# A change to a kernel

A Trainium2 kernel in raw Bass for eight cores. Each change is traced through the code before it is run; then its result is given, and at the end why.

## The inputs

From the reference program:

~~~python
kernel_name = 'mk_adj_resnorm_d1_adj_r2_4d41e1'
_drawn_inputs = setup_inputs
def setup_inputs(seed: int=0):
    np.random.seed(seed)
    _w = jnp.asarray
    def _rec_inputs():
        import jax
        import jax.numpy as jnp
        _gk = jax.random.key(seed)
        x = -0.003407 + 1.001 * jax.random.normal(jax.random.fold_in(_gk, 1), (64, 128, 64), jnp.float32)
        _w = (1.0 + jnp.arange(128, dtype=jnp.float32)) ** (-0.5)
        _w = _w / _w.mean()
        _pij = jnp.clip(0.125 * _w[:, None] * _w[None, :], 0.0, 1.0)
        _a = jax.random.uniform(jax.random.fold_in(_gk, 2), (64, 128, 128)) < _pij
        _a = jnp.logical_or(_a, jnp.swapaxes(_a, -1, -2))
        _a = jnp.logical_or(_a, jnp.eye(128, dtype=bool))
        _af = _a.astype(jnp.float32)
        _af = _af * jax.random.uniform(jax.random.fold_in(_gk, 3), (64, 128, 128), jnp.float32, 0.05, 0.999994)
        adj = _af
        return (x, adj)
    x, adj = _rec_inputs()
    def _L0_gnn_setup():
        import jax, jax.numpy as jnp
        import numpy as np
        B, N, F_IN, H = (4, 256, 64, 128)
        key = jax.random.key(seed)
        ks = jax.random.split(key, 14)
        s = lambda fan_in: 1.0 / np.sqrt(fan_in)
        inp = {'x': jax.random.normal(ks[0], (B, N, F_IN), dtype=jnp.float32), 'adj': jax.random.uniform(ks[1], (B, N, N), dtype=jnp.float32), 'skip_conn': 0, 'W_e1': jax.random.uniform(ks[2], (2 * F_IN, H), minval=-s(2 * F_IN), maxval=s(2 * F_IN)), 'b_e1': jax.random.uniform(ks[3], (H,), minval=-s(2 * F_IN), maxval=s(2 * F_IN)), 'W_e2': jax.random.uniform(ks[4], (H, H), minval=-s(H), maxval=s(H)), 'b_e2': jax.random.uniform(ks[5], (H,), minval=-s(H), maxval=s(H)), 'W_n1': jax.random.uniform(ks[6], (H, H), minval=-s(H), maxval=s(H)), 'b_n1': jax.random.uniform(ks[7], (H,), minval=-s(H), maxval=s(H)), 'W_n2': jax.random.uniform(ks[8], (H, H), minval=-s(H), maxval=s(H)), 'b_n2': jax.random.uniform(ks[9], (H,), minval=-s(H), maxval=s(H)), 'W_out': jax.random.uniform(ks[10], (F_IN + H, F_IN), minval=-s(F_IN + H), maxval=s(F_IN + H)), 'b_out': jax.random.uniform(ks[11], (F_IN + H,), minval=-s(F_IN + H), maxval=s(F_IN + H))[:F_IN]}
        return inp
    _L0_gnn_all = _L0_gnn_setup()
    _L0_gnn_in = {k: v for k, v in _L0_gnn_all.items() if k in ('W_e1', 'b_e1', 'W_e2', 'b_e2', 'W_n1', 'b_n1', 'W_n2', 'b_n2', 'W_out', 'b_out')}
    del _L0_gnn_all
    return {'x': x, 'adj': adj, 'L0_gnn_W_e1': _L0_gnn_in['W_e1'], 'L0_gnn_b_e1': _L0_gnn_in['b_e1'], 'L0_gnn_W_e2': _L0_gnn_in['W_e2'], 'L0_gnn_b_e2': _L0_gnn_in['b_e2'], 'L0_gnn_W_n1': _L0_gnn_in['W_n1'], 'L0_gnn_b_n1': _L0_gnn_in['b_n1'], 'L0_gnn_W_n2': _L0_gnn_in['W_n2'], 'L0_gnn_b_n2': _L0_gnn_in['b_n2'], 'L0_gnn_W_out': _L0_gnn_in['W_out'], 'L0_gnn_b_out': _L0_gnn_in['b_out']}
def setup_inputs(seed=0):
    import zlib
    import numpy as np
    out = dict(_drawn_inputs(seed))
    spreads = {}
    factors = {'L0_gnn_b_e1': 4.353, 'L0_gnn_b_n1': 8.0, 'L0_gnn_b_n2': 3.846}
    for name, (base, spread) in spreads.items():
        noise = np.random.default_rng([zlib.crc32(name.encode()), seed]).standard_normal(out[name].shape)
        drawn = base * np.exp(spread * noise) if base else spread * noise
        out[name] = jnp.asarray(drawn.astype(out[name].dtype))
    for name, factor in factors.items():
        out[name] = (out[name] * factor).astype(out[name].dtype)
    return out
~~~

## The kernel

This version passes the check below.

~~~python
from contextlib import ExitStack
import concourse.bass as bass
from concourse import mybir
ALU = mybir.AluOpType
ACT = mybir.ActivationFunctionType
F32 = mybir.dt.float32
BF16 = mybir.dt.bfloat16
CORES = 8
TJ = 8
BANK = 512
Z_RING = 3
Y_RING = 5
P_RING = 4
A_RING = 12
CHUNK = 2
FIRST_TILES = 8
COUPLES, LATE_COUPLES, END_COUPLES, MORE_FROM, END = 3, 4, 2, 4, 2
POOL_REST = 4
FIRST_Y = 4
DVE_FIRST, ACT_FIRST = (0, 1, 4, 5), (2, 3, 6, 7)
LATE = 2
RELU_LEAD = (3, 4, 5, 6, 7, 7)
WARM_FIRST, WARM_NEXT = 8, 7
DMA = 16
LN_EPS = 1e-5
GROUPS = ((0, 1), (2, 3), (4, 5), (6,), (7,))
PARTS = ((1, 3), (3, 5), (5, 7), (7, 8))
PE_VU, PE_ROWS = (8, 29, 52, 84), 21
ACT_VU, ACT_ROWS = ((0, 4), (1, 7), (3, 3), (5, 3)), (1, 3)
PACK_CHUNK, X_CHUNK, NAT_CHUNK = 9, (11, 21, 36), (16, 32, 48, 56, 60)
ADD_EYE = 15
PE_NODE = (6, 10, 13)
ACT_BIAS, ACT_PREP, ACT_NODE, ACT_ROOT = (0, 6), (2, 1), (3, 5), 6
DVE_NORM = (29, 30, 30, 31, 31)
def build_gnn(nc, x_ones, adj_t, adj_n, adj_first, pack, edge_pack, node_pack, out_pack, out):
    K, B, N = x_ones.shape
    F = K - 1
    H = edge_pack.shape[0]
    TILES = N // TJ
    PAIRS = TILES // 2
    ALL = TILES * B
    CHUNKS = ALL // CHUNK
    HALF = BANK // N
    assert N == 128 and H == 128 and TJ == 2 * HALF and TILES % CHUNK == 0 and FIRST_TILES % CHUNK == 0
    assert sum(GROUPS, ()) == tuple(range(B)) and all(len(g) <= 2 for g in GROUPS)
    with ExitStack() as ctx:
        def sb(name, shape, dt=F32):
            return ctx.enter_context(nc.sbuf_tensor(name, shape, dt))
        def ps(name, shape):
            return ctx.enter_context(nc.psum_tensor(name, shape, F32))
        def sem(name):
            return ctx.enter_context(nc.semaphore(name))
        first_pack = sb("first_pack", [K, 2 * H + N])
        w_v, w_u = first_pack[:, 0:H], first_pack[:, H:2 * H]
        first_x = first_pack[:, 2 * H:2 * H + N]
        edge_sb = sb("edge_sb", [H, H + 1])
        w_e2, b_e2 = edge_sb[:, 0:H], edge_sb[:, H:H + 1]
        node_sb = sb("node_sb", [H, 2 * H + F + 2])
        w_n1, w_n2 = node_sb[:, 0:H], node_sb[:, H:2 * H]
        w_out_h = node_sb[:, 2 * H:2 * H + F]
        b_n1, b_n2 = node_sb[:, 2 * H + F:2 * H + F + 1], node_sb[:, 2 * H + F + 1:2 * H + F + 2]
        out_sb = sb("out_sb", [K, 2 * F])
        w_out_x, eye = out_sb[:, 0:F], out_sb[:, F:2 * F]
        neg_b_e2 = sb("neg_b_e2", [H, 1])
        mean_x = sb("mean_x", [K, 1])
        mean_h = sb("mean_h", [H, 1])
        spare_x = sb("spare_x", [K, F])
        spare_h = sb("spare_h", [H, F])
        x_sb = sb("x_sb", [K, B, N])
        adj_nat = sb("adj_nat", [N, B, N])
        adj_wide = sb("adj_wide", [H, A_RING, CHUNK, TJ, N])
        first_vu = sb("first_vu", [H, 2, N])
        vu = sb("vu", [H, len(PARTS), 2, 2, N])
        b_wide = sb("b_wide", [H, N])
        b_rows = sb("b_rows", [N, H])
        agg = sb("agg", [H, B, N])
        y_ring = sb("y_ring", [H, Y_RING, 2 * TJ, N])
        prod = sb("prod", [H, P_RING, TJ, N])
        node1 = sb("node1", [H, 2 * N])
        node2 = sb("node2", [H, 2 * N])
        squares = sb("squares", [N, 2, F])
        total = sb("total", [N, 2])
        var4 = sb("var4", [N, 2])
        inv2 = sb("inv2", [N, 2])
        std = sb("std", [N, 2])
        rstd = sb("rstd", [N, 2])
        quarter_eps = sb("quarter_eps", [N, 1])
        y_out = sb("y_out", [N, 2, 2, F])
        root_in = sb("root_in", [N, 1])
        zeros = sb("zeros", [H, 2 * N], BF16)
        z_ps = ps("z_ps", [H, Z_RING, TJ, N])
        act_bank = ps("act_bank", [H, BANK])
        first_ps = act_bank[:, 0:2 * N]
        first_sums = act_bank[:, 2 * N:4 * N].rearrange("p (s n) -> p s n", s=2)
        node_bank = ps("node_bank", [H, BANK])
        first_pack_in = sem("first_pack_in")
        edge_pack_in = sem("edge_pack_in")
        node_pack_in = sem("node_pack_in")
        out_pack_in = sem("out_pack_in")
        x_in = [sem(f"x_in_{part}") for part in range(len(PARTS))]
        adj_nat_in = [sem(f"adj_nat_in_{g}") for g in range(len(GROUPS))]
        neg_b_set = sem("neg_b_set")
        x0_in = sem("x0_in")
        root_in_set = sem("root_in_set")
        zeros_set = sem("zeros_set")
        eps_set = sem("eps_set")
        tile_in = [sem(f"tile_in_{t}") for t in range(FIRST_TILES)]
        adj_in = [sem(f"adj_in_{s}") for s in range(A_RING)]
        vu_done = sem("vu_done")
        first_saved = sem("first_saved")
        vu_saved = sem("vu_saved")
        rows_mm = sem("rows_mm")
        rows_saved = sem("rows_saved")
        b_wide_set = sem("b_wide_set")
        first_y_dve = sem("first_y_dve")
        first_y_act = sem("first_y_act")
        y_sum = sem("y_sum")
        y_ready = sem("y_ready")
        z_ready = sem("z_ready")
        z_free = sem("z_free")
        first_summed = sem("first_summed")
        first_saved_of = sem("first_saved_of")
        rest_set = sem("rest_set")
        eye_added = sem("eye_added")
        means_done = sem("means_done")
        out_weights_set = sem("out_weights_set")
        node_mm = sem("node_mm")
        node_act = sem("node_act")
        squared = sem("squared")
        root_done = sem("root_done")
        norm_step = sem("norm_step")
        stored = [sem(f"stored_{s}") for s in range(2)]
        NORM = len(DVE_NORM)
        LAST = len(GROUPS) - 1
        ends = {group[-1] + 1: g for g, group in enumerate(GROUPS)}
        def couples(tile):
            if tile >= ALL - END:
                return END_COUPLES
            return LATE_COUPLES if tile >= ALL - TILES + MORE_FROM else COUPLES
        def paired(tile, n):
            return n % 2 == 0 and n // 2 < couples(tile)
        def pieces(b):
            if b < B - 1:
                return [(0, TILES, COUPLES)]
            return [(0, MORE_FROM, COUPLES), (MORE_FROM, TILES - END, LATE_COUPLES)]
        def of_couples(a, piece, which):
            lo, hi, many = piece
            return a.rearrange("p (t q two) -> p t q two", q=TJ // 2, two=2)[:, lo:hi, 0:many, which]
        def relu_lead(pair):
            return min(RELU_LEAD[pair] if pair < len(RELU_LEAD) else pair + 2, PAIRS * B - 1)
        def z_of(tile):
            return z_ps[:, tile % Z_RING]
        def rows(a):
            return a.rearrange("p j i -> p (j i)")
        def node_ps(g):
            return (act_bank if g == LAST else node_bank)[:, 0:2 * N]
        def dev_ps(g):
            if g == LAST:
                return z_of(ALL)[:, HALF, 0:2 * F]
            return node_bank[:, 2 * N:2 * N + 2 * F]
        def std2(g):
            if g == LAST:
                return z_of(ALL)[:, HALF + 1, 0:2]
            return node_bank[:, 2 * N + 2 * F:2 * N + 2 * F + 2]
        def freed(tile, half):
            return 2 * tile + half + 1
        def v_of(b):
            return vu[:, (b - 1) // 2, 0, (b - 1) % 2, :] if b else first_vu[:, 0, :]
        def u_of(b):
            return vu[:, (b - 1) // 2, 1, (b - 1) % 2, :] if b else first_vu[:, 1, :]
        def flat(a):
            return a.rearrange("p b n -> p (b n)")
        block = ctx.enter_context(nc.Block())
        @block.sync
        def _(sp):
            def first_tile(t):
                dst = adj_wide[:, t // CHUNK, t % CHUNK].rearrange("p j i -> p (j i)")
                sp.dma_start(dst, adj_first[t]).then_inc(tile_in[t], DMA)
            def x_part(part):
                some = slice(*PARTS[part])
                sp.dma_start(x_sb[:, some], x_ones[:, some]).then_inc(x_in[part], DMA)
            def nat_part(g):
                some = slice(GROUPS[g][0], GROUPS[g][-1] + 1)
                sp.dma_start(adj_nat[:, some], adj_n[:, some]).then_inc(adj_nat_in[g], DMA)
            def adj_chunk(c):
                if c >= A_RING:
                    sp.wait_ge(z_free, freed((c - A_RING) * CHUNK + CHUNK - 1, 1))
                b, q = divmod(c, TILES // CHUNK)
                src = adj_t[b, q * CHUNK * TJ:(q + 1) * CHUNK * TJ, :].rearrange("j i -> (j i)")
                sp.dma_start(adj_wide[:, c % A_RING].rearrange("p t j i -> p (t j i)"),
                             src.partition_broadcast(H)).then_inc(adj_in[c % A_RING], DMA)
            def store(g):
                first, size = GROUPS[g][0], len(GROUPS[g])
                sp.wait_ge(norm_step, NORM * (g + 1))
                sp.dma_start(out[first:first + size].rearrange("b n f -> n b f"), y_out[:, g % 2, 0:size, :]
                             ).then_inc(stored[g % 2], DMA)
            sp.dma_start(first_pack[:], pack).then_inc(first_pack_in, DMA)
            sp.dma_start(edge_sb[:], edge_pack).then_inc(edge_pack_in, DMA)
            for t in range(FIRST_TILES):
                first_tile(t)
                if t == 5:
                    sp.dma_start(x_sb[:, 0:1], x_ones[:, 0:1]).then_inc(x0_in, DMA)
                    x_part(0)
            for c in range(FIRST_TILES // CHUNK, CHUNKS):
                adj_chunk(c)
                if c in X_CHUNK:
                    x_part(X_CHUNK.index(c) + 1)
                if c in NAT_CHUNK:
                    nat_part(NAT_CHUNK.index(c))
                if c == PACK_CHUNK:
                    sp.dma_start(node_sb[:], node_pack).then_inc(node_pack_in, DMA)
                    sp.dma_start(out_sb[:], out_pack).then_inc(out_pack_in, DMA)
                if c == 40:
                    store(0)
                if c == 56:
                    store(1)
            for g in range(2, LAST + 1):
                store(g)
            sp.wait_ge(stored[0], DMA * (LAST // 2 + 1))
            sp.wait_ge(stored[1], DMA * ((LAST + 1) // 2))
        @block.gpsimd
        def _(pool):
            def rest(b):
                pool.wait_ge(first_saved_of, b + 1)
                for piece in pieces(b):
                    first, second = of_couples(agg[:, b, :], piece, 0), of_couples(agg[:, b, :], piece, 1)
                    ins = nc.gpsimd.tensor_tensor(second, second, first, ALU.subtract)
                ins.then_inc(rest_set, 1)
            for pair in range(FIRST_Y // 2, PAIRS * B):
                b, p = divmod(pair, PAIRS)
                if pair == FIRST_Y // 2:
                    pool.wait_ge(first_saved, 1)
                if b and p == 0:
                    pool.wait_ge(vu_saved, (b + 1) // 2)
                if pair >= Y_RING:
                    pool.wait_ge(z_ready, 4 * (pair - Y_RING + 1))
                lo, at = max(0, FIRST_Y - 2 * pair) * TJ, p * 2 * TJ
                y = y_ring[:, pair % Y_RING, lo:, :]
                shape = [H, 2 * TJ - lo, N]
                each_v = v_of(b).unsqueeze(1).broadcast_to(shape)
                each_u = u_of(b)[:, at + lo:at + 2 * TJ].unsqueeze(2).broadcast_to(shape)
                nc.gpsimd.tensor_tensor(y, each_v, each_u, ALU.add).then_inc(y_sum, 1)
                if b and p == POOL_REST:
                    rest(b - 1)
                if pair == ADD_EYE:
                    pool.wait_ge(out_pack_in, DMA)
                    nc.gpsimd.tensor_tensor(w_out_x, w_out_x, eye, ALU.add).then_inc(eye_added, 1)
            rest(B - 1)
            pool.wait_ge(first_summed, ALL)
            pool.wait_ge(z_free, freed(ALL - 1, 0))
            piece = (TILES - END, TILES, END_COUPLES)
            first, second = of_couples(agg[:, B - 1, :], piece, 0), of_couples(agg[:, B - 1, :], piece, 1)
            nc.gpsimd.tensor_tensor(second, second, first, ALU.subtract).then_inc(rest_set, 1)
        @block.scalar
        def _(act):
            act.wait_ge(root_in_set, 1)
            nc.scalar.activation(root_in[:], root_in[:], ACT.Sqrt)
            def first_y(tile, nodes):
                for n in nodes:
                    j = tile * TJ + n
                    ins = nc.scalar.activation(y_ring[:, tile // 2, tile % 2 * TJ + n, :], first_vu[:, 0, :],
                                               ACT.Relu, bias=first_vu[:, 1, j:j + 1])
                    if n % HALF == HALF - 1:
                        ins.then_inc(first_y_act, 1)
            def save_vu(part):
                lo, hi = PARTS[part]
                act.wait_ge(vu_done, part + 2)
                src = node_bank[:].rearrange("p (s b n) -> p s b n", s=2, b=2)[:, :, 0:hi - lo, :]
                nc.scalar.activation(vu[:, part, :, 0:hi - lo, :], src, ACT.Copy).then_inc(vu_saved, 1)
            def save_rows():
                act.wait_ge(rows_mm, 1)
                nc.scalar.activation(b_rows[:], node_bank[:, 0:H], ACT.Copy).then_inc(rows_saved, 1)
            def relu_y(pair):
                act.wait_ge(y_sum, pair + 1 - FIRST_Y // 2)
                slot = y_ring[:, pair % Y_RING, max(0, FIRST_Y - 2 * pair) * TJ:, :]
                nc.scalar.activation(slot, slot, ACT.Relu).then_inc(y_ready, 1)
            def sum_firsts(tile):
                b, t = divmod(tile, TILES)
                for n in range(0, 2 * couples(tile), 2):
                    if n % HALF == 0:
                        act.wait_ge(z_free, freed(tile, n // HALF))
                    p = prod[:, tile % P_RING, n, :]
                    to = (agg if tile >= ALL - END else first_sums)[:, b if tile >= ALL - END else b % 2,
                                                                    t * TJ + n:t * TJ + n + 1]
                    ins = nc.scalar.activation(p, p, ACT.Copy, accum_out=to)
                ins.then_inc(first_summed, 1)
            def save_firsts(b):
                act.wait_ge(first_summed, TILES * b + pieces(b)[-1][1])
                for piece in pieces(b):
                    ins = nc.scalar.activation(of_couples(agg[:, b, :], piece, 0),
                                               of_couples(first_sums[:, b % 2, :], piece, 0), ACT.Copy)
                ins.then_inc(first_saved_of, 1)
            def spread_bias():
                act.wait_ge(zeros_set, 1)
                act.wait_ge(edge_pack_in, DMA)
                nc.scalar.activation(b_wide[:], zeros[:, 0:N], ACT.Identity, bias=b_e2).then_inc(b_wide_set, 1)
            def prepare():
                act.wait_ge(node_pack_in, DMA)
                nc.scalar.activation(spare_h[:], w_out_h, ACT.Copy, scale=-1.0 / F, accum_out=mean_h[:]
                                     ).then_inc(means_done, 1)
                act.wait_ge(eye_added, 1)
                nc.scalar.activation(spare_x[:], w_out_x, ACT.Copy, scale=-1.0 / F, accum_out=mean_x[:]
                                     ).then_inc(means_done, 1)
                act.wait_ge(means_done, 2)
                nc.scalar.activation(w_out_h, w_out_h, ACT.Identity, bias=mean_h[:]).then_inc(out_weights_set, 1)
                nc.scalar.activation(w_out_x, w_out_x, ACT.Identity, bias=mean_x[:]).then_inc(out_weights_set, 1)
            def node_relu(g, layer):
                dst, bias = ((node1, b_n1), (node2, b_n2))[layer]
                cols = len(GROUPS[g]) * N
                act.wait_ge(node_mm, 3 * g + layer + 1)
                nc.scalar.activation(dst[:, 0:cols], node_ps(g)[:, 0:cols], ACT.Relu, bias=bias
                                     ).then_inc(node_act, 1)
            def root(g):
                size = len(GROUPS[g])
                act.wait_ge(node_mm, 3 * g + 3)
                if g:
                    act.wait_ge(norm_step, NORM * g)
                for k in range(size):
                    ins = nc.scalar.activation(squares[:, k, :], dev_ps(g)[:, k * F:(k + 1) * F], ACT.Square,
                                               accum_out=total[:, k:k + 1])
                ins.then_inc(squared, 1)
                act.wait_ge(squared, g + 1)
                act.wait_ge(eps_set, 1)
                nc.scalar.activation(std2(g)[:, 0:size], total[:, 0:size], ACT.Sqrt, bias=quarter_eps[:],
                                     scale=0.25 / F).then_inc(root_done, 1)
            act.wait_ge(vu_done, 1)
            nc.scalar.activation(first_vu[:].rearrange("p s n -> p (s n)"), first_ps, ACT.Copy
                                 ).then_inc(first_saved, 1)
            act.wait_ge(first_saved, 1)
            first_y(0, ACT_FIRST)
            first_y(1, ACT_FIRST)
            first_y(2, range(TJ))
            relu_y(FIRST_Y // 2)
            for b in range(B):
                for p in range(PAIRS):
                    pair = PAIRS * b + p
                    for n in range(relu_lead(pair - 1) + 1 if pair else FIRST_Y // 2 + 1, relu_lead(pair) + 1):
                        relu_y(n)
                    if b and p == 0:
                        save_firsts(b - 1)
                    if b in ends and p in ACT_NODE:
                        node_relu(ends[b], ACT_NODE.index(p))
                    if b in ends and p == ACT_ROOT and ends[b] < LAST - 1:
                        root(ends[b])
                    if (b, p) in ACT_VU:
                        save_vu(ACT_VU.index((b, p)))
                    if (b, p) == ACT_ROWS:
                        save_rows()
                    if (b, p) == ACT_BIAS:
                        spread_bias()
                    if (b, p) == ACT_PREP:
                        prepare()
                    for tile in (2 * pair, 2 * pair + 1):
                        if tile == ALL - END:
                            save_firsts(B - 1)
                        sum_firsts(tile)
            node_relu(LAST, 0)
            root(LAST - 1)
            node_relu(LAST, 1)
            root(LAST)
        @block.vector
        def _(dve):
            nc.vector.memset(zeros[:], 0.0).then_inc(zeros_set, 1)
            nc.vector.memset(root_in[:], 1.0).then_inc(root_in_set, 1)
            nc.vector.memset(quarter_eps[:], 0.25 * LN_EPS).then_inc(eps_set, 1)
            dve.wait_ge(first_saved, 1)
            for tile, nodes in ((0, DVE_FIRST), (1, DVE_FIRST), (3, range(TJ))):
                for n in nodes:
                    j = tile * TJ + n
                    ins = nc.vector.tensor_scalar(y_ring[:, tile // 2, tile % 2 * TJ + n, :], first_ps[:, 0:N],
                                                  first_vu[:, 1, j:j + 1], 0.0, ALU.add, ALU.max)
                    if n % HALF == HALF - 1 or n % HALF == 1 and nodes == DVE_FIRST:
                        ins.then_inc(first_y_dve, 1)
            dve.wait_ge(edge_pack_in, DMA)
            nc.vector.tensor_scalar(neg_b_e2[:], b_e2, -1.0, None, ALU.mult).then_inc(neg_b_set, 1)
            dve.wait_ge(neg_b_set, 1)
            def adj_landed(tile):
                c = tile // CHUNK
                if tile < FIRST_TILES:
                    dve.wait_ge(tile_in[tile], DMA)
                elif tile % CHUNK == 0:
                    dve.wait_ge(adj_in[c % A_RING], DMA * (c // A_RING + (c % A_RING >= FIRST_TILES // CHUNK)))
            def adj_of(tile):
                return adj_wide[:, tile // CHUNK % A_RING, tile % CHUNK]
            def edges(tile, half):
                b, t = divmod(tile, TILES)
                dve.wait_ge(z_ready, 2 * tile + half + 1)
                if half == 0 and tile >= P_RING:
                    dve.wait_ge(first_summed, tile - P_RING + 1)
                for n in range(half * HALF, (half + 1) * HALF):
                    if tile == ALL - 1 and n == TJ - LATE:
                        dve.wait_ge(z_ready, 2 * ALL + 1)
                    if n % 2 and paired(tile, n - 1):
                        continue
                    last = n + paired(tile, n)
                    e = z_of(tile)[:, n:last + 1, :]
                    if tile == ALL - 1 and n >= TJ - LATE:
                        e = z_of(ALL)[:, n - TJ + LATE:last + 1 - TJ + LATE, :]
                    ins = nc.vector.scalar_tensor_tensor(
                        out=prod[:, tile % P_RING, n:last + 1, :] if paired(tile, n) else e, in0=e, scalar=neg_b_e2[:],
                        in1=adj_of(tile)[:, n:last + 1, :], op0=ALU.max, op1=ALU.mult,
                        accum_out=agg[:, b, t * TJ + last:t * TJ + last + 1])
                ins.then_inc(z_free, 1)
            def norm(g, step):
                size = len(GROUPS[g])
                if step == 0:
                    dve.wait_ge(squared, g + 1)
                    for k in range(size):
                        ins = nc.vector.tensor_scalar(var4[:, k:k + 1], total[:, k:k + 1], 0.25 / F, 0.25 * LN_EPS,
                                                      ALU.mult, ALU.add)
                if step == 1:
                    dve.wait_ge(root_done, g + 1)
                    ins = nc.vector.reciprocal(inv2[:, 0:size], std2(g)[:, 0:size])
                if step == 2:
                    dve.wait_ge(norm_step, NORM * g + 2)
                    for k in range(size):
                        ins = nc.vector.scalar_tensor_tensor(
                            out=std[:, k:k + 1], in0=var4[:, k:k + 1], scalar=inv2[:, k:k + 1],
                            in1=std2(g)[:, k:k + 1], op0=ALU.mult, op1=ALU.add)
                if step == 3:
                    dve.wait_ge(norm_step, NORM * g + 3)
                    ins = nc.vector.reciprocal(rstd[:, 0:size], std[:, 0:size])
                if step == 4:
                    dve.wait_ge(norm_step, NORM * g + 4)
                    if g >= 2:
                        dve.wait_ge(stored[g % 2], DMA * (g // 2))
                    for k in range(size):
                        ins = nc.vector.tensor_scalar(y_out[:, g % 2, k, :], dev_ps(g)[:, k * F:(k + 1) * F],
                                                      rstd[:, k:k + 1], None, ALU.mult)
                ins.then_inc(norm_step, 1)
            for b in range(B):
                for t in range(TILES):
                    tile = TILES * b + t
                    adj_landed(tile)
                    for half in range(2):
                        edges(tile, half)
                        for step, at in enumerate(DVE_NORM):
                            if b in ends and ends[b] < LAST - 1 and at == 2 * t + half:
                                norm(ends[b], step)
            for g in (LAST - 1, LAST):
                for step in range(NORM):
                    norm(g, step)
        @block.tensor
        def _(pe):
            def first_products():
                pe.wait_ge(first_pack_in, DMA)
                nc.tensor.matmul(first_ps[:, 0:N], w_v, first_x, start=True, stop=True)
                nc.tensor.matmul(first_ps[:, N:2 * N], w_u, first_x, start=True, stop=True).then_inc(vu_done, 1)
            def vu_products(part):
                lo, hi = PARTS[part]
                pe.wait_ge(x_in[part], DMA)
                if part == 1:
                    pe.wait_ge(rows_saved, 1)
                if part > 1:
                    pe.wait_ge(norm_step, NORM * (part - 1))
                for side, w in enumerate((w_v, w_u)):
                    ins = nc.tensor.matmul(node_bank[:, side * 2 * N:(side * 2 + hi - lo) * N], w,
                                           flat(x_sb[:, lo:hi]), start=True, stop=True)
                ins.then_inc(vu_done, 1)
            def bias_rows():
                pe.wait_ge(vu_saved, 1)
                pe.wait_ge(node_pack_in, DMA)
                pe.wait_ge(b_wide_set, 1)
                nc.tensor.matmul(node_bank[:, 0:H], b_wide[:], w_n1, start=True, stop=True).then_inc(rows_mm, 1)
            def z_half(tile, half):
                pair = tile // 2
                if tile < FIRST_Y:
                    if tile != 2:
                        pe.wait_ge(first_y_dve, 2 * min(tile, 2) + half + 1)
                    if tile != 3:
                        pe.wait_ge(first_y_act, 2 * tile + half + 1)
                elif half == 0 and tile % 2 == 0:
                    pe.wait_ge(y_ready, pair + 1 - FIRST_Y // 2)
                if tile >= Z_RING:
                    pe.wait_ge(z_free, freed(tile - Z_RING, half))
                at = tile % 2 * TJ + half * HALF
                y = y_ring[:, pair % Y_RING, at:at + HALF, :]
                z = z_of(tile)[:, half * HALF:(half + 1) * HALF, :]
                if tile < ALL - 1 or half == 0:
                    nc.tensor.matmul(rows(z), w_e2, rows(y), start=True, stop=True).then_inc(z_ready, 1)
                else:
                    early = HALF - LATE
                    nc.tensor.matmul(rows(z[:, 0:early]), w_e2, rows(y[:, 0:early]), start=True, stop=True
                                     ).then_inc(z_ready, 1)
                    pe.wait_ge(z_free, freed(ALL - Z_RING, 0))
                    nc.tensor.matmul(rows(z_of(ALL)[:, 0:LATE]), w_e2, rows(y[:, early:]), start=True, stop=True
                                     ).then_inc(z_ready, 1)
            def out_x_product(g, k, b):
                nc.tensor.matmul(dev_ps(g)[:, k * F:(k + 1) * F], x_sb[:, b, :], w_out_x, start=True, stop=False)
            def node_product(g, layer):
                first, size = GROUPS[g][0], len(GROUPS[g])
                cols = size * N
                if layer == 0:
                    pe.wait_ge(adj_nat_in[g], DMA)
                    if g == 0:
                        pe.wait_ge(x0_in, DMA)
                    if g < LAST:
                        pe.wait_ge(vu_saved, min(g + 2, len(PARTS)))
                    if g == 0:
                        pe.wait_ge(node_pack_in, DMA)
                    elif g < LAST:
                        pe.wait_ge(norm_step, NORM * g)
                    else:
                        pe.wait_ge(z_free, freed(ALL - Z_RING, 1))
                        for k, b in enumerate(GROUPS[g]):
                            out_x_product(g, k, b)
                        pe.wait_ge(first_saved_of, B)
                    nc.tensor.matmul(node_ps(g)[:, 0:cols], b_rows[:], flat(adj_nat[:, first:first + size]), start=True,
                                     stop=False)
                    pe.wait_ge(z_free, freed(TILES * (GROUPS[g][-1] + 1) - 1, 1))
                    pe.wait_ge(rest_set, GROUPS[g][-1] + 1 + (g == LAST))
                    nc.tensor.matmul(node_ps(g)[:, 0:cols], w_n1, flat(agg[:, first:first + size]), start=False,
                                     stop=True).then_inc(node_mm, 1)
                if layer == 1:
                    pe.wait_ge(node_act, 2 * g + 1)
                    nc.tensor.matmul(node_ps(g)[:, 0:cols], w_n2, node1[:, 0:cols], start=True, stop=True
                                     ).then_inc(node_mm, 1)
                if layer == 2:
                    if g == 0:
                        pe.wait_ge(out_weights_set, 2)
                    pe.wait_ge(node_act, 2 * g + 2)
                    for k, b in enumerate(GROUPS[g]):
                        if g < LAST:
                            out_x_product(g, k, b)
                        mm = nc.tensor.matmul(dev_ps(g)[:, k * F:(k + 1) * F], node2[:, k * N:(k + 1) * N], w_out_h, start=False, stop=True)
                    mm.then_inc(node_mm, 1)
            def keep_busy(times):
                for _ in range(times):
                    nc.tensor.matmul(rows(z_ps[:, 0, 0:2, :]), zeros[:, 0:H], zeros[:], start=True, stop=True)
            pe.wait_ge(zeros_set, 1)
            keep_busy(WARM_FIRST)
            first_products()
            keep_busy(WARM_NEXT)
            pe.wait_ge(edge_pack_in, DMA)
            for b in range(B):
                for t in range(TILES):
                    tile = TILES * b + t
                    for half in range(2):
                        z_half(tile, half)
                    if tile in PE_VU:
                        vu_products(PE_VU.index(tile))
                    if tile == PE_ROWS:
                        bias_rows()
                    if b in ends and t in PE_NODE:
                        node_product(ends[b], PE_NODE.index(t))
            for layer in range(3):
                node_product(LAST, layer)
def kernel(x, adj, L0_gnn_W_e1, L0_gnn_b_e1, L0_gnn_W_e2, L0_gnn_b_e2, L0_gnn_W_n1, L0_gnn_b_n1,
           L0_gnn_W_n2, L0_gnn_b_n2, L0_gnn_W_out, L0_gnn_b_out):
    import numpy as np
    import concourse.bacc as bacc
    from concourse.bass_utils import run_bass_kernel_spmd
    def laid(a):
        return np.ascontiguousarray(a)
    def column(a):
        return laid(np.asarray(a).reshape(-1, 1))
    def row(a):
        return laid(np.asarray(a).reshape(1, -1))
    x, adj = np.asarray(x), np.asarray(adj)
    features, hidden = x.shape[2], np.asarray(L0_gnn_W_e2).shape[0]
    x_t, adj_t, adj_n = x.transpose(2, 0, 1), adj.transpose(0, 2, 1), adj.transpose(1, 0, 2)
    x_ones = np.concatenate([x_t, np.ones((1,) + x_t.shape[1:], x.dtype)])
    w_e1 = np.asarray(L0_gnn_W_e1)
    for_v = np.concatenate([w_e1[features:], np.zeros((1, hidden), w_e1.dtype)])
    for_u = np.concatenate([w_e1[:features], row(L0_gnn_b_e1)])
    edge_pack = np.concatenate([np.asarray(L0_gnn_W_e2), column(L0_gnn_b_e2)], axis=1)
    w_out, b_out = np.asarray(L0_gnn_W_out), row(L0_gnn_b_out)
    node_pack = np.concatenate([np.asarray(L0_gnn_W_n1), np.asarray(L0_gnn_W_n2), w_out[features:],
                                column(L0_gnn_b_n1), column(L0_gnn_b_n2)], axis=1)
    eye = np.concatenate([np.eye(features, dtype=x.dtype), np.zeros((1, features), x.dtype)])
    out_pack = np.concatenate([np.concatenate([w_out[:features], b_out]), eye], axis=1)
    weights = {"edge_pack": laid(edge_pack), "node_pack": laid(node_pack), "out_pack": laid(out_pack)}
    per_core = x.shape[0] // CORES
    in_maps = []
    for core in range(CORES):
        mine = slice(core * per_core, (core + 1) * per_core)
        pack = np.concatenate([for_v, for_u, x_ones[:, core * per_core]], axis=1)
        adj_rows = adj_t[core * per_core, 0:FIRST_TILES * TJ].reshape(FIRST_TILES, 1, -1)
        adj_first = np.broadcast_to(adj_rows, (FIRST_TILES, hidden, adj_rows.shape[2]))
        in_maps.append({"x_ones": laid(x_ones[:, mine]), "adj_t": laid(adj_t[mine]), "adj_n": laid(adj_n[:, mine]),
                        "adj_first": laid(adj_first), "pack": laid(pack), **weights})
    nc = bacc.Bacc("TRN2", target_bir_lowering=False, num_devices=1)
    args = [nc.dram_tensor(name, a.shape, mybir.dt.from_np(a.dtype), kind="ExternalInput").ap()
            for name, a in in_maps[0].items()]
    out = nc.dram_tensor("out", (per_core,) + x.shape[1:], F32, kind="ExternalOutput").ap()
    build_gnn(nc, *args, out)
    result = run_bass_kernel_spmd(nc, in_maps, core_ids=list(range(CORES)))
    return np.concatenate([core["out"] for core in result.results], axis=0)
~~~

## The check

Each version is built for the chip and then run in the instruction-level simulator with its race detector on. The run must end, and the outputs must be finite and agree with the reference within bounds. A version can fail by a data race, a semaphore race, a deadlock, NaN or inf, wrong values, a read of memory that it has not written, or a refusal by the build. The simulator fills memory that was never written with NaN and refuses most reads of bytes that still belong to an earlier tile. The race detector takes semaphore waits and drains, with what follows from them, as order. Queue order serves between TensorE's matmuls and transposes, except in the row-tile case below; on another engine it does not order a compute instruction's write after an earlier compute instruction's read, whatever the distance. It also counts as data races, when nothing orders them, two engines on one PSUM bank and 32-partition quadrant, reads included; two matmuls from different row tiles of one tiling mode into one bank and quadrant; and two Pool instructions in which different Q7 cores both read or both write the same 16 partitions, the cores being counted from each operand's start partition. A wait on an engine's compute instruction covers its earlier compute instructions. Most reads of SBUF or PSUM bytes last written under another tensor's name are refused, padding included.

## Change 1, to the kernel above

~~~diff
--- before.py
+++ after.py
@@ -25,14 +25,14 @@
 LN_EPS = 1e-5
 GROUPS = ((0, 1), (2, 3), (4, 5), (6,), (7,))
 PARTS = ((1, 3), (3, 5), (5, 7), (7, 8))
-PE_VU, PE_ROWS = (8, 29, 52, 84), 21
-ACT_VU, ACT_ROWS = ((0, 4), (1, 7), (3, 3), (5, 3)), (1, 3)
+PE_VU, PE_ROWS = (6, 29, 52, 84), 21
+ACT_VU, ACT_ROWS = ((0, 2), (1, 7), (3, 3), (5, 3)), (1, 3)
 PACK_CHUNK, X_CHUNK, NAT_CHUNK = 9, (11, 21, 36), (16, 32, 48, 56, 60)
 ADD_EYE = 15
 PE_NODE = (6, 10, 13)
 ACT_BIAS, ACT_PREP, ACT_NODE, ACT_ROOT = (0, 6), (2, 1), (3, 5), 6
 DVE_NORM = (29, 30, 30, 31, 31)
-def build_gnn(nc, x_ones, adj_t, adj_n, adj_first, pack, edge_pack, node_pack, out_pack, out):
+def build_gnn(nc, x_ones, x_two, w_two, adj_t, adj_n, adj_first, pack, edge_pack, node_pack, out_pack, out):
     K, B, N = x_ones.shape
     F = K - 1
     H = edge_pack.shape[0]
@@ -53,8 +53,11 @@
         first_pack = sb("first_pack", [K, 2 * H + N])
         w_v, w_u = first_pack[:, 0:H], first_pack[:, H:2 * H]
         first_x = first_pack[:, 2 * H:2 * H + N]
-        edge_sb = sb("edge_sb", [H, H + 1])
-        w_e2, b_e2 = edge_sb[:, 0:H], edge_sb[:, H:H + 1]
+        edge_sb = sb("edge_sb", [H, H + 2])
+        w_e2, b_e2, b_e1 = edge_sb[:, 0:H], edge_sb[:, H:H + 1], edge_sb[:, H + 1:H + 2]
+        two_w = sb("two_w", [2 * F, 2 * H])
+        two_x = sb("two_x", [2 * F, len(PARTS), N])
+        half_b_e1 = sb("half_b_e1", [H, 1])
         node_sb = sb("node_sb", [H, 2 * H + F + 2])
         w_n1, w_n2 = node_sb[:, 0:H], node_sb[:, H:2 * H]
         w_out_h = node_sb[:, 2 * H:2 * H + F]
@@ -89,18 +92,20 @@
         root_in = sb("root_in", [N, 1])
         zeros = sb("zeros", [H, 2 * N], BF16)
         z_ps = ps("z_ps", [H, Z_RING, TJ, N])
-        act_bank = ps("act_bank", [H, BANK])
+        side_ps = ps("side_ps", [H, 2, BANK])
+        act_bank, node_bank = side_ps[:, 0], side_ps[:, 1]
         first_ps = act_bank[:, 0:2 * N]
         first_sums = act_bank[:, 2 * N:4 * N].rearrange("p (s n) -> p s n", s=2)
-        node_bank = ps("node_bank", [H, BANK])
         first_pack_in = sem("first_pack_in")
         edge_pack_in = sem("edge_pack_in")
         node_pack_in = sem("node_pack_in")
         out_pack_in = sem("out_pack_in")
         x_in = [sem(f"x_in_{part}") for part in range(len(PARTS))]
+        two_w_in = sem("two_w_in")
+        half_b_set = sem("half_b_set")
+        out_x_in = [sem(f"out_x_in_{g}") for g in range(len(GROUPS))]
         adj_nat_in = [sem(f"adj_nat_in_{g}") for g in range(len(GROUPS))]
         neg_b_set = sem("neg_b_set")
-        x0_in = sem("x0_in")
         root_in_set = sem("root_in_set")
         zeros_set = sem("zeros_set")
         eps_set = sem("eps_set")
@@ -165,9 +170,9 @@
         def freed(tile, half):
             return 2 * tile + half + 1
         def v_of(b):
-            return vu[:, (b - 1) // 2, 0, (b - 1) % 2, :] if b else first_vu[:, 0, :]
+            return vu[:, (b - 1) // 2, (b - 1) % 2, 0, :] if b else first_vu[:, 0, :]
         def u_of(b):
-            return vu[:, (b - 1) // 2, 1, (b - 1) % 2, :] if b else first_vu[:, 1, :]
+            return vu[:, (b - 1) // 2, (b - 1) % 2, 1, :] if b else first_vu[:, 1, :]
         def flat(a):
             return a.rearrange("p b n -> p (b n)")
         block = ctx.enter_context(nc.Block())
@@ -177,11 +182,11 @@
                 dst = adj_wide[:, t // CHUNK, t % CHUNK].rearrange("p j i -> p (j i)")
                 sp.dma_start(dst, adj_first[t]).then_inc(tile_in[t], DMA)
             def x_part(part):
-                some = slice(*PARTS[part])
-                sp.dma_start(x_sb[:, some], x_ones[:, some]).then_inc(x_in[part], DMA)
+                sp.dma_start(two_x[:, part], x_two[:, part]).then_inc(x_in[part], DMA)
             def nat_part(g):
                 some = slice(GROUPS[g][0], GROUPS[g][-1] + 1)
                 sp.dma_start(adj_nat[:, some], adj_n[:, some]).then_inc(adj_nat_in[g], DMA)
+                sp.dma_start(x_sb[:, some], x_ones[:, some]).then_inc(out_x_in[g], DMA)
             def adj_chunk(c):
                 if c >= A_RING:
                     sp.wait_ge(z_free, freed((c - A_RING) * CHUNK + CHUNK - 1, 1))
@@ -198,8 +203,8 @@
             sp.dma_start(edge_sb[:], edge_pack).then_inc(edge_pack_in, DMA)
             for t in range(FIRST_TILES):
                 first_tile(t)
-                if t == 5:
-                    sp.dma_start(x_sb[:, 0:1], x_ones[:, 0:1]).then_inc(x0_in, DMA)
+                if t == 4:
+                    sp.dma_start(two_w[:], w_two).then_inc(two_w_in, DMA)
                     x_part(0)
             for c in range(FIRST_TILES // CHUNK, CHUNKS):
                 adj_chunk(c)
@@ -265,8 +270,9 @@
             def save_vu(part):
                 lo, hi = PARTS[part]
                 act.wait_ge(vu_done, part + 2)
-                src = node_bank[:].rearrange("p (s b n) -> p s b n", s=2, b=2)[:, :, 0:hi - lo, :]
-                nc.scalar.activation(vu[:, part, :, 0:hi - lo, :], src, ACT.Copy).then_inc(vu_saved, 1)
+                act.wait_ge(half_b_set, 1)
+                src = side_ps[:, 0:hi - lo, 0:2 * N].rearrange("p b (s n) -> p b s n", s=2)
+                nc.scalar.activation(vu[:, part, 0:hi - lo], src, ACT.Identity, bias=half_b_e1[:]).then_inc(vu_saved, 1)
             def save_rows():
                 act.wait_ge(rows_mm, 1)
                 nc.scalar.activation(b_rows[:], node_bank[:, 0:H], ACT.Copy).then_inc(rows_saved, 1)
@@ -374,6 +380,7 @@
             dve.wait_ge(edge_pack_in, DMA)
             nc.vector.tensor_scalar(neg_b_e2[:], b_e2, -1.0, None, ALU.mult).then_inc(neg_b_set, 1)
             dve.wait_ge(neg_b_set, 1)
+            nc.vector.tensor_scalar(half_b_e1[:], b_e1, 0.5, None, ALU.mult).then_inc(half_b_set, 1)
             def adj_landed(tile):
                 c = tile // CHUNK
                 if tile < FIRST_TILES:
@@ -453,9 +460,14 @@
                     pe.wait_ge(rows_saved, 1)
                 if part > 1:
                     pe.wait_ge(norm_step, NORM * (part - 1))
-                for side, w in enumerate((w_v, w_u)):
-                    ins = nc.tensor.matmul(node_bank[:, side * 2 * N:(side * 2 + hi - lo) * N], w,
-                                           flat(x_sb[:, lo:hi]), start=True, stop=True)
+                if part == 0:
+                    pe.wait_ge(two_w_in, DMA)
+                for side in range(2):
+                    for k in range(hi - lo):
+                        rows_k = slice(k * F, (k + 1) * F)
+                        ins = nc.tensor.matmul(side_ps[:, k, side * N:(side + 1) * N],
+                                               two_w[rows_k, side * H:(side + 1) * H], two_x[rows_k, part],
+                                               start=True, stop=True)
                 ins.then_inc(vu_done, 1)
             def bias_rows():
                 pe.wait_ge(vu_saved, 1)
@@ -492,8 +504,7 @@
                 cols = size * N
                 if layer == 0:
                     pe.wait_ge(adj_nat_in[g], DMA)
-                    if g == 0:
-                        pe.wait_ge(x0_in, DMA)
+                    pe.wait_ge(out_x_in[g], DMA)
                     if g < LAST:
                         pe.wait_ge(vu_saved, min(g + 2, len(PARTS)))
                     if g == 0:
@@ -563,7 +574,9 @@
     w_e1 = np.asarray(L0_gnn_W_e1)
     for_v = np.concatenate([w_e1[features:], np.zeros((1, hidden), w_e1.dtype)])
     for_u = np.concatenate([w_e1[:features], row(L0_gnn_b_e1)])
-    edge_pack = np.concatenate([np.asarray(L0_gnn_W_e2), column(L0_gnn_b_e2)], axis=1)
+    edge_pack = np.concatenate([np.asarray(L0_gnn_W_e2), column(L0_gnn_b_e2), column(L0_gnn_b_e1)], axis=1)
+    w_sides = np.concatenate([w_e1[features:], w_e1[:features]], axis=1)
+    w_two = laid(np.concatenate([w_sides, w_sides]))
     w_out, b_out = np.asarray(L0_gnn_W_out), row(L0_gnn_b_out)
     node_pack = np.concatenate([np.asarray(L0_gnn_W_n1), np.asarray(L0_gnn_W_n2), w_out[features:],
                                 column(L0_gnn_b_n1), column(L0_gnn_b_n2)], axis=1)
@@ -577,7 +590,9 @@
         pack = np.concatenate([for_v, for_u, x_ones[:, core * per_core]], axis=1)
         adj_rows = adj_t[core * per_core, 0:FIRST_TILES * TJ].reshape(FIRST_TILES, 1, -1)
         adj_first = np.broadcast_to(adj_rows, (FIRST_TILES, hidden, adj_rows.shape[2]))
-        in_maps.append({"x_ones": laid(x_ones[:, mine]), "adj_t": laid(adj_t[mine]), "adj_n": laid(adj_n[:, mine]),
+        x_mine = x_t[:, mine]
+        x_two = np.concatenate([x_mine[:, 1::2], x_mine[:, [2, 4, 6, 0]]])
+        in_maps.append({"x_ones": laid(x_ones[:, mine]), "x_two": laid(x_two), "w_two": w_two, "adj_t": laid(adj_t[mine]), "adj_n": laid(adj_n[:, mine]),
                         "adj_first": laid(adj_first), "pack": laid(pack), **weights})
     nc = bacc.Bacc("TRN2", target_bir_lowering=False, num_devices=1)
     args = [nc.dram_tensor(name, a.shape, mybir.dt.from_np(a.dtype), kind="ExternalInput").ap()
~~~

### Trace

1. Hunks in order.
- `PE_VU[0]` goes from 8 to 6, and `ACT_VU[0]` from `(0, 4)` to `(0, 2)`.
- `build_gnn` gains `x_two` and `w_two`. `edge_sb` gains a column `b_e1`. `two_w`, `two_x` and `half_b_e1` are new in SBUF.
- `act_bank` and `node_bank` become the two banks of one PSUM tensor `side_ps`.
- Semaphores `two_w_in`, `half_b_set` and `out_x_in[g]` come in, and `x0_in` goes.
- `v_of` and `u_of` swap the batch and side indices of `vu`.
- SP: `x_part` loads `two_x`, `nat_part` also loads `x_sb`, and `two_w` is loaded after first tile 4.
- ACT: `save_vu` reads `side_ps[:, 0:hi - lo, 0:2 * N]` with a bias.
- DVE: `half_b_e1` is computed.
- PE: `vu_products` issues K=64 matmuls, batch k into bank k of `side_ps`. `node_product` waits on `out_x_in[g]`.
- Host: packing for the new inputs.

2. Space and argument order. PSUM: `z_ps` is 3*8*128*4 = 12288 bytes, six banks, and `side_ps` is two, so all eight are used as before. SBUF grows by about 3 KiB on a total near 190 KiB, under the roughly 208 KiB usable. The `in_maps` order `x_ones, x_two, w_two, adj_t, ...` matches the signature. Closed.

3. Are the new operands right in value? `x_mine[:, 1::2]` gives batches 1, 3, 5, 7 on rows 0-63; `[2, 4, 6, 0]` sits on rows 64-127. Part 0 uses k=0 for batch 1 and k=1 for batch 2; part 3 has `hi - lo` = 1 and uses batch 7 only. `w_two` stacks `[v side | u side]` twice, so side 0 is v at columns 0:128 and side 1 is u at 128:256. `save_vu` views each bank's 256 columns as `(s n)`, giving the order (batch, side), which `v_of` and `u_of` follow. Half of `b_e1` goes to v and half to u, so the sum carries the whole bias; batch 0 still takes its bias through `first_pack`. Values agree.

4. Is the row tiling legal? k=0 uses partitions 0-63 and k=1 uses 64-127, with weights and moving operand starting alike. The two row tiles write different banks: `side_ps[:, 0]` and `side_ps[:, 1]`. Side 1 of k=0 returns to bank 0 from the same row tile as side 0 of k=0. No two row tiles of one tiling mode share a bank, so the row-tile rule is kept.

5. Are the new SBUF reads preceded by writes? `two_w` is awaited by `two_w_in` at part 0, and later parts follow in PE order. `two_x[:, part]` is awaited by `x_in[part]`. `half_b_e1` is written after `edge_pack_in`, and `save_vu` waits `half_b_set`. `x_sb` of each group is awaited through `out_x_in[g]` in layer 0, before any `out_x_product` of that group. These reads are covered.

6. Does the earlier position deadlock? At pair 2, ACT waits `vu_done` >= 2 before it has issued `sum_firsts(4)`. PE issues part 0 after `z_half(6, 1)`, which waits `z_free` >= `freed(3, 1)` = 8 and `y_ready` >= 2. DVE `edges(3)` does not wait on `first_summed`, because 3 < `P_RING`. `relu_y(3)` was issued at pair 0, as `relu_lead(0)` = 3. So PE reaches part 0 without tile 4's sums, and ACT is released. Part 1 at tile 29 needs `rows_saved`, issued at pair 11, before `save_vu(1)` at pair 15. No cycle appears.

7. What else lives in bank 0 of `side_ps`? Previously the vu products wrote `node_bank` alone. Now, for k=0, PE writes `side_ps[:, 0, 0:256]`, which is `act_bank`. Its columns 0:256 were `first_ps`, read by ACT's `first_saved` copy and by DVE's first y. Could those reads still be running? PE's tile 0 to 3 products wait for `first_y_dve` and `first_y_act`, whose last increments come after those reads. Those accesses are ordered.

8. Columns 256:512 of the same bank are `first_sums`. ACT writes them throughout: `sum_firsts(tile)` ends in `nc.scalar.activation(p, p, ACT.Copy, accum_out=to)` with `to` in `first_sums` for every tile below `ALL - END`. The bytes differ from the PE output, but the bank and the quadrants do not. The Trainium skill's PSUM page says two engines collide on one bank and quadrant even at disjoint columns, so the guard has to be by bank.

9. Is there a wait between PE part 0 and `sum_firsts(0..3)`? ACT's queue up to there is: `relu_y(2)`, `relu_y(3)`, sums of tiles 0 and 1, `relu_y(4)`, sums of tiles 2 and 3, `relu_y(5)`, then `save_vu(0)`. Sums of tile 3 wait for `z_free` >= 7 and >= 8. PE at part 0 has waited for `z_free` >= 8, `x_in[0]`, `two_w_in`, and through tile 6 `y_ready` >= 2, which is `relu_y(3)`, issued before `sum_firsts(0)`. None of these carries a later ACT increment.

10. Might DVE carry it indirectly? `edges(4, 0)` waits `first_summed` >= 1, but PE has only needed `z_free` 8, which is `edges(3, 1)`; that precedes `edges(4)`. So no `first_summed` count reaches PE before part 0. PE's matmul into bank 0 and ACT's accumulator writes for tiles 0 to 3 are unordered. In timing they are close too: both sides are let go by the same `z_free` value 8. `save_vu(0)` orders only the sums after it.

11. The later parts repeat this. Part 1, after tile 29, waits `z_free` for tile 26 and `rows_saved`, whose ACT copy was at pair 11, tile 22. DVE's `edges(26)` needs `first_summed` >= 23, so sums of tiles 23 to 28 remain unordered against the k=0 matmul. At parts 2 and 3, tiles 52 and 84, `norm_step` covers older groups only, while recent sums are still being written into bank 0. `start=True` clears only bits, so the ACT data itself survives on paper; the fault is the concurrent bank access.

12. Weighing. Values, space, operand legality and progress hold. The unordered PE write against ACT accumulator writes in bank 0 exists on every schedule, first met at part 0 after tile 6, where nothing PE has waited for covers `sum_firsts(0..3)`. The race detector counts two engines on one bank and quadrant, so the forecast is a data race by PSUM bank conflict.

Verdict before the run: it fails with a data race (chance of passing: 4 in 100).

### Result

The version failed with a data race.

~~~text
PsumBankConflict: PSUM bank conflict (core 0): PE WRITE(side_ps) and the earlier Activation WRITE(side_ps) both use PSUM bank 6, partitions 0-31, and nothing orders them: the earlier instruction is Activation instruction #33 and engine PE is only synchronized with Activation instructions through #20.
Prior Instruction I-404 : ACT Activation wait:S[z_free]>=8 out=[dt.float32@prod_set+3584:[[4096, 128], [1, 128]], dt.float32@side_ps_set+284:[[1024, 128], [1, 1]]] in=[dt.float32@prod_set+3584:[[4096, 128], [1, 128]], 0, 1, 0] func=ActivationFunctionType.Copy  update:S[first_summed]++1
Current Instruction I-2471 :  PE Matmult wait:S[two_w_in]>=16 out=[dt.float32@side_ps_set:[[1024, 128], [1, 128]]] in=[dt.float32@two_x_set:[[512, 64], [1, 128]], dt.float32@two_w_set:[[256, 64], [1, 128]]] start_tensor_calc=True stop_tensor_calc=True tile_size=(64, 128) tile_position=(0, 0) 
~~~

## Trying a fix

Steps 8 to 11 found it. I-404 is tile 3's `accum_out` into `first_sums` (column 284-256=28, node 3*8+4); I-2471 is part 0's k=0 product in bank 6. Moving `first_sums` to SBUF clears every part and keeps both row tiles in separate banks.

~~~diff
--- before.py
+++ after.py
@@ -96,5 +96,5 @@
         act_bank, node_bank = side_ps[:, 0], side_ps[:, 1]
         first_ps = act_bank[:, 0:2 * N]
-        first_sums = act_bank[:, 2 * N:4 * N].rearrange("p (s n) -> p s n", s=2)
+        first_sums = sb("first_sums", [H, 2, N])
         first_pack_in = sem("first_pack_in")
         edge_pack_in = sem("edge_pack_in")
~~~

ACT then touches bank 6 only in the first copy, `save_vu` and the last group, each handed over by `first_y_dve`, `vu_done`, `vu_saved`, `node_mm` or `node_act`. Reuse of `first_sums` stays ordered through `first_summed` and `z_free`. SBUF gains 1 KiB, for about 187 KiB. The K=64 products at partitions 64-127 had not yet been reached, so a hidden fault there is the main risk. Chance of passing: 88 in 100.

The patched version passed the check.

The pass confirms that moving `first_sums` removes the conflict at all four parts and that no second fault was hidden: the K=64 products at partitions 64-127 and the bias halves passed too. It does not show how a chip behaves, since the patched version was not run on one. The patch cures the fault without a new wait. It gives up 1 KiB of SBUF per partition and the sums' place in PSUM.

## Why change 1 failed

The deciding rule comes from the check and from the Trainium skill's PSUM page: two engines on one bank and quadrant need an order, even at disjoint columns. Before the change the vu products of batches 1 to 7 wrote `node_bank` alone, so once `first_ps` had been read, PE left the bank of `first_sums` alone until the last group, which waits for `first_saved_of`.

The page measured such overlaps as `PSUM_COLLISION`, with a colliding ScalarE write mostly dropped, so a chip is harmed whenever the two overlap.

The trace in hindsight. The forecast was right, by the right cause. Steps 8 to 10 decided it: bank 0 of `side_ps` holds `first_sums`, and nothing PE waits for covers `sum_firsts(0..3)`.

Step 11 is false in "sums of tiles 23 to 28 remain unordered". `z_half(28, 0)` waits `y_ready` >= 13, which is `relu_y(14)`. ACT issues that at pair 12, after the sums of tile 23, so tile 23 is ordered. Tile 29's sums come before `save_vu(1)` at pair 15 and only need tile 29's `z_free`. The range is 24 to 29; the fault there stands.

Step 2 overstates the total: the tensors as printed come to about 182 KiB before the change and 185 KiB after it, so its conclusion that they fit stands.

Step 6 makes a small slip: the `y_ready` >= 2 wait is in `z_half(6, 0)`, under `half == 0`, not in `z_half(6, 1)`. PE has still passed it before part 0.

The pass of the patched version settles steps 3, 4 and 6 in the simulator, since the patch leaves the values, the row tiling and every wait as the change wrote them.

To carry over. When a matmul's output moves into another PSUM bank, list every engine that uses that bank in any columns, and find for each a wait that covers its latest access; disjoint columns do not separate two engines.
